# Patch embedding, head-mixing attention, recurrent scan and two mixture-of-experts layers

A Trainium2 kernel in raw Bass, and a series of changes to it. Each change is traced through the code, then its result is given.

The kernel runs 544 tokens (32 images of 17) as five row tiles of at most 119 rows, with each engine following its own instruction stream and semaphores ordering all sharing. PE writes transposes and matmuls into the eight banks of `ps`; ScalarE and VectorE drain them, and `evac_transposed` collects the transposed tokens in `xt` for the next matmuls. Each expert layer is driven by `periods`, while SP, in a loop of its own, loads weights into two alternating slots, ScalarE makes the rounded high parts and GpSimd makes the low parts of the weights. VectorE adds each expert's output into `h`, weighted by the routing result `comb`. Several buffers share SBUF bytes through stacks that are closed before the next group is allocated, so their lifetimes rest on the same semaphores.

## The inputs

The reference program's inputs, by name, type and shape:

~~~text
x: float32 [32, 3, 64, 64]
cls_tok: float32 [1, 1, 192]
L0_tok_W: float32 [192, 768]
L0_tok_b: float32 [192]
L0_attn_w_qkv: float32 [192, 576]
L0_attn_b_qkv: float32 [576]
L0_attn_w_l: float32 [12, 12]
L0_attn_b_l: float32 [12]
L0_attn_w_w: float32 [12, 12]
L0_attn_b_w: float32 [12]
L0_attn_w_proj: float32 [192, 192]
L0_attn_b_proj: float32 [192]
L0_ffn_norm_scale: float32 [192]
L0_ffn_gate_w: float32 [16, 192]
L0_ffn_gate_b: float32 [16]
L0_ffn_mlp1_w: float32 [16, 768, 192]
L0_ffn_mlp1_b: float32 [16, 768]
L0_ffn_mlp2_w: float32 [16, 192, 384]
L0_ffn_mlp2_b: float32 [16, 192]
L1_attn_Wb: float32 [192, 192]
L1_attn_bb: float32 [192]
L1_attn_Wd: float32 [192, 1]
L1_attn_bd: float32 [1]
L1_attn_Wi: float32 [192, 192]
L1_attn_bi: float32 [192]
L1_attn_gamma: float32 [192]
L1_attn_beta: float32 [192]
L1_ffn_router_w: float32 [192, 8]
L1_ffn_wi: float32 [8, 192, 768]
L1_ffn_wo: float32 [8, 768, 192]
~~~

## The kernel

This version passes the check below. Parts that the changes do not touch are left out, as marked.

~~~python
from contextlib import ExitStack
import concourse.bass as bass
from concourse import mybir
F32 = mybir.dt.float32
F32R = mybir.dt.float32r
BF16 = mybir.dt.bfloat16
ALU = mybir.AluOpType
ACT = mybir.ActivationFunctionType
AX_X = mybir.AxisListType.X
IMAGES, PATCHES, DIM = 32, 16, 192
SEQ = PATCHES + 1
TOKENS = IMAGES * SEQ
IMG_TILE = 7
TILE = IMG_TILE * SEQ
NTILES = -(-IMAGES // IMG_TILE)
TILE_IMGS = [min(IMG_TILE, IMAGES - IMG_TILE * i) for i in range(NTILES)]
ROWS = [n * SEQ for n in TILE_IMGS]
HALF = TOKENS // 2
KA, KB = 128, DIM - 128
PIX = 768
PIXC = PIX // 128
HEADS, HDIM = 12, 16
HG = HEADS // 2
HROWS = HG * SEQ
# ... lines 25 to 29 left out
NBLK = DIM // 3
LIMIT = 7.0
EPS = 1e-5
PI = 3.14159265358979
TWO_PI_HI = 6.28125
TWO_PI_LO = 2 * PI - TWO_PI_HI
MAGIC = 12582912.0
def layout(blocks):
    at, out = 0, {}
    for name, n in blocks:
        out[name] = (at, n)
        at += n
    return out, at
# ... lines 43 to 49 left out
RW, RW_COLS = layout([
    ("ind", TOKENS), ("tokb", DIM), ("ones", 128), ("bv", DIM), ("bp", DIM), ("bw", HEADS * SEQ),
    ("gb", E0), ("b2", DIM)])
def build(nc, xp, tokw, rows, pk1, pk2, w0, w1, out):
    ctx = ExitStack()
    with ctx:
        def sb(name, shape, dt=F32, stack=ctx):
            return stack.enter_context(nc.sbuf_tensor(name, shape, dt))
        def sem(name):
            return ctx.enter_context(nc.semaphore(name))
# ... lines 60 to 64 left out
        xw = sb("xw", [128, NTILES, DIM])
        xt = sb("xt", [128, 2, TOKENS])
        stats = sb("stats", [128, NTILES, 6])
        mv = sb("mv", [128, NTILES, 2])
        sd = sb("sd", [128, NTILES])
        rstd = sb("rstd", [128, NTILES])
        ssq = sb("ssq", [128, NTILES])
        gl = sb("gl", [128, NTILES, E0])
        gmax = sb("gmax", [128, NTILES])
        gsum = sb("gsum", [128, NTILES])
        grec = sb("grec", [128, NTILES])
        gexp = sb("gexp", [128, NTILES, E0])
        rank = sb("rank", [128, NTILES, E0])
        comb = sb("comb", [128, NTILES, E0])
        eps_t = sb("eps_t", [128, 1])
        hpi_t = sb("hpi_t", [128, 1])
        eps_col, half_pi_col = eps_t[:, 0:1], hpi_t[:, 0:1]
        comb_t = sb("comb_t", [16, NTILES, 128])
        b1x = sb("b1x", [128, E0 * 6])
        xa_hi = sb("xa_hi", [128, TOKENS], F32R)
        xa_lo = sb("xa_lo", [128, TOKENS], F32R)
        xb_hi = sb("xb_hi", [128, TOKENS], F32R)
        xb_hl = sb("xb_hl", [128, TOKENS], F32R)
        raw1 = [sb(f"raw1_{k}", [128, 2 * W1C]) for k in range(2)]
        raw2 = [sb(f"raw2_{k}", [128, W2C1]) for k in range(2)]
        w1_hi = [sb(f"w1_hi{k}", [128, 2 * W1C], F32R) for k in range(2)]
        w1_lo = [sb(f"w1_lo{k}", [128, 2 * W1C], F32R) for k in range(2)]
        early = ExitStack()
        pk1_sb = sb("pk1_sb", [128, PK1_COLS], stack=early)
        xp_sb = sb("xp_sb", [128, PIXC * TOKENS], stack=early)
        tokw_sb = sb("tokw_sb", [128, PIXC, DIM], stack=early)
        q_sb = sb("q_sb", [128, 2, TOKENS], stack=early)
        k_sb = sb("k_sb", [128, 2, TOKENS], stack=early)
        v_sb = sb("v_sb", [128, NTILES, DIM], stack=early)
        lg = sb("lg", [128, 4, HALF], stack=early)
# ... lines 100 to 103 left out
        wmix = sb("wmix", [128, 2, HG * 2, SEQ], stack=early)
        abd = [sb(f"abd{k}", [128, HEADS, TILE], stack=early) for k in range(2)]
        qg = sb("qg", [128, 2, IMAGES, HEADS * SEQ], stack=early)
        early.close()
        scan = ExitStack()
        bvec = sb("bvec", [128, 3, HALF], stack=scan)
        bsq = sb("bsq", [128, 3, HALF], stack=scan)
# ... lines 111 to 118 left out
        half_ang = sb("half_ang", [128, HALF], stack=scan)
        turns = sb("turns", [128, HALF], stack=scan)
        habs = sb("habs", [128, HALF], stack=scan)
        sin_h = sb("sin_h", [128, HALF], stack=scan)
        cos_h = sb("cos_h", [128, HALF], stack=scan)
        rmat = sb("rmat", [128, SEQ, 3, 4, IMAGES // 2], stack=scan)
        hs = sb("hs", [128, SEQ, 4, IMAGES // 2], stack=scan)
        prod = sb("prod", [128, 3, 4, IMAGES // 2], stack=scan)
        hz = sb("hz", [128, 3, TOKENS], stack=scan)
        scan.close()
        hid_hi = [sb(f"hid_hi{k}", [128, C1, TOKENS], F32R) for k in range(2)]
        hid_lo = [sb(f"hid_lo{k}", [128, C1, TOKENS], F32R) for k in range(2)]
        w2_hi = [sb(f"w2_hi{k}", [128, W2C1], F32R) for k in range(2)]
        w2_lo = [sb(f"w2_lo{k}", [128, W2C1], F32R) for k in range(2)]
        lin = sb("lin", [128, C0, TOKENS])
        cmp_a = sb("cmp_a", [128, NTILES, E0, E0], BF16)
        cmp_b = sb("cmp_b", [128, NTILES, E0, E0], BF16)
        glu = sb("glu", [128, C0, TOKENS])
        gact = sb("gact", [128, C0, TOKENS])
        aval = sb("aval", [128, C0, TOKENS])
        ps = ctx.enter_context(nc.psum_tensor("ps", [128, 8, 512], F32))
        def p1(name, r=128):
            a, n = PK1[name]
            return pk1_sb[0:r, a:a + n]
        def p2(name, r=128):
            a, n = PK2[name]
            return pk2_sb[0:r, a:a + n]
        def rw(name, r=1):
            a, n = RW[name]
            return rows_sb[0:r, a:a + n]
        def tile_cols(i):
            return slice(TILE * i, TILE * i + ROWS[i])
        tokw_in, rows_in, pk1_in, pk2_in, ident_in = (sem(n) for n in ("tokw_in", "rows_in", "pk1_in", "pk2_in", "ident_in"))
        xp_in = [sem(f"xp_in{i}") for i in range(NTILES)]
# ... lines 153 to 167 left out
        rt = [dict(mm=sem(f"rt{k}_mm"), step=sem(f"rt{k}_step"), shift=sem(f"rt{k}_shift"), exp=sem(f"rt{k}_exp"),
                   comb=sem(f"rt{k}_comb")) for k in range(2)]
        b1_ready, hx_ready = sem("b1_ready"), sem("hx_ready")
        ct_mm, ct_ready, b2_mm, base_ready = (sem(n) for n in ("ct_mm", "ct_ready", "b2_mm", "base_ready"))
        moe = [dict(raw1=[sem(f"m{k}_raw1_{j}") for j in range(2)], raw2=[sem(f"m{k}_raw2_{j}") for j in range(2)],
                    **{n: sem(f"m{k}_{n}") for n in ("w1_hi", "w1_lo", "w2_hi", "w2_lo", "up", "glu", "lin", "clamp",
                                                     "gact", "aval", "hid_hi", "hid_lo", "down", "y")})
               for k in range(2)]
        wall_mm, bvec_ready, dec_ready, inj_ready = (sem(n) for n in ("wall_mm", "bvec_ready", "dec_ready", "inj_ready"))
        nsq_ready, norm_ready, ang_ready, sin_ready, rot_step, scan_step, scan_done = (
            sem(n) for n in ("nsq_ready", "norm_ready", "ang_ready", "sin_ready", "rot_step", "scan_step", "scan_done"))
        base2_ready, hz_act, hz_dve, ht_mm, ht_ready, h3_ready = (
            sem(n) for n in ("base2_ready", "hz_act", "hz_dve", "ht_mm", "ht_ready", "h3_ready"))
        stored = sem("stored")
        LAYERS = [
            dict(E=E0, C=C0, W2=W2C0, dram=w0, s=moe[0]),
            dict(E=E1, C=C1, W2=W2C1, dram=w1, s=moe[1]),
        ]
        def periods(eng, n_experts, period):
            period(0, 0, 0, True, True, True)
            with eng.Fori(0, n_experts // 2 - 1) as i:
                period(2 * i + 1, 1, i, False, True, True)
                period(2 * i + 2, 0, i + 1, False, True, True)
            period(n_experts - 1, 1, n_experts // 2 - 1, False, True, False)
            period(n_experts, 0, n_experts // 2, False, False, False)
        block = ctx.enter_context(nc.Block())
        @block.sync
        def _(sp):
            sp.dma_start(tokw_sb[:], tokw.rearrange("p (c d) -> p c d", d=DIM)).then_inc(tokw_in, 16)
            for i in range(NTILES):
                cols = slice(PIXC * TILE * i, PIXC * (TILE * i + ROWS[i]))
                sp.dma_start(xp_sb[:, cols], xp[:, cols]).then_inc(xp_in[i], 16)
                if i == 0:
                    sp.dma_start(rows_sb[:], rows).then_inc(rows_in, 16)
            def load1(layer, dram, e, k):
                sp.dma_start(raw1[k][:], dram[bass.ds(e, 1), :, 0:2 * W1C].rearrange("a p c -> (a p) c"))\
                  .then_inc(layer["s"]["raw1"][k], 16)
            def load2(layer, dram, e, k):
                n = layer["W2"]
                sp.dma_start(raw2[k][:, 0:n], dram[bass.ds(e, 1), :, 2 * W1C:2 * W1C + n].rearrange("a p c -> (a p) c"))\
                  .then_inc(layer["s"]["raw2"][k], 16)
            for n, layer in enumerate(LAYERS):
                s = layer["s"]
                for k in range(2):
                    if n:
                        sp.wait_ge(LAYERS[0]["s"]["w1_hi"], 2 * (E0 - 1 + k))
                        sp.wait_ge(LAYERS[0]["s"]["w1_lo"], 2 * (E0 - 1 + k))
                    load1(layer, layer["dram"], k, k)
                    if n:
                        sp.wait_ge(LAYERS[0]["s"]["w2_hi"], E0 - 1 + k)
                        sp.wait_ge(LAYERS[0]["s"]["w2_lo"], E0 - 1 + k)
                    load2(layer, layer["dram"], k, k)
                with sp.Fori(0, layer["E"] // 2 - 1) as i:
                    for k in range(2):
                        sp.wait_ge(s["w1_hi"], 4 * i + 2 * k + 2)
# ... lines 223 to 231 left out
        @block.scalar
        def _(act):
            act.dma_start(ident[:], pk1[:, 0:128]).then_inc(ident_in, 16)
            act.dma_start(pk1_sb[:], pk1).then_inc(pk1_in, 16)
            act.dma_start(pk2_sb[:], pk2).then_inc(pk2_in, 16)
            def root(k):
                act.wait_ge(ln[k]["mean"], NTILES)
                act.wait_ge(cleared, 6)
                act.activation(sd[:], mv[:, :, 1], ACT.Sqrt, bias=eps_col).then_inc(ln[k]["sd"], 1)
            def evac_transposed(k, b0, n=KB):
                act.wait_ge(tr[k]["mm"], NTILES)
                act.activation(xt[:, 0, 0:4 * TILE].rearrange("p (t c) -> p t c", t=4),
                               ps[:, b0, :].rearrange("p (t c) -> p t c", t=4)[:, :, 0:TILE], ACT.Copy)\
                   .then_inc(tr[k]["act"], 1)
                act.activation(xt[:, 0, 4 * TILE:TOKENS], ps[:, b0 + 2, 0:ROWS[4]], ACT.Copy).then_inc(tr[k]["act"], 1)
                act.activation(xt[0:n, 1, 4 * TILE:TOKENS], ps[0:n, b0 + 2, 128:128 + ROWS[4]], ACT.Copy)\
                   .then_inc(tr[k]["act"], 1)
            def split_x(k, t):
                act.wait_ge(tr[t]["act"], 3)
                act.wait_ge(tr[t]["dve"], 1)
                act.activation(xa_hi[:], xt[:, 0, :], ACT.Copy).then_inc(xhi[k], 1)
                act.activation(xb_hi[:], xt[:, 1, :], ACT.Copy).then_inc(xhi[k], 1)
                act.activation(xb_hl[0:64, :], xt[0:64, 1, :], ACT.Copy).then_inc(xhi[k], 1)
            def split_w1(layer, e, k, pair, reused):
                s = layer["s"]
                act.wait_ge(s["raw1"][k], 16 * pair + 16)
                if reused:
                    act.wait_ge(s["up"], 6 * e - 6)
                for a in (0, W1C):
                    act.activation(w1_hi[k][:, a:a + W1C], raw1[k][:, a:a + W1C], ACT.Copy).then_inc(s["w1_hi"], 1)
            def split_w2(layer, e, k, pair, reused):
                s = layer["s"]
                act.wait_ge(s["raw2"][k], 16 * pair + 16)
                if reused:
                    act.wait_ge(s["down"], NTILES * e - NTILES)
                act.activation(w2_hi[k][:, 0:layer["W2"]], raw2[k][:, 0:layer["W2"]], ACT.Copy).then_inc(s["w2_hi"], 1)
            for i, r in enumerate(ROWS):
                act.wait_ge(tok_mm, i + 1)
                if i == 0:
                    act.wait_ge(cleared, 6)
                act.activation(h[0:r, i, :], ps[0:r, i, 0:DIM], ACT.Copy).then_inc(h0_ready, 1)
            root(0)
            evac_transposed(0, 5)
            act.wait_ge(pk1_in, 16)
            for c, K in ((0, KA), (1, KB)):
# ... lines 277 to 280 left out
            for g in range(HG):
                act.activation(qg[0:KB, 1, :, g * SEQ:(g + 1) * SEQ], q_sb[0:KB, 1, :].rearrange("p (b n) -> p b n", n=SEQ),
                               ACT.Copy, scale=p1("wl")[0:KB, HEADS + g:HEADS + g + 1]).then_inc(qg_act, 1)
            for i, r in enumerate(ROWS):
                act.wait_ge(v_mm, i + 1)
                act.activation(v_sb[0:r, i, :], ps[0:r, i, 0:DIM], ACT.Copy).then_inc(v_ready, 1)
            for n in range(5):
                if n < 4:
                    act.wait_ge(sc_mm, n + 1)
                    act.activation(lg[0:HROWS, n, :], ps[0:HROWS, n, 0:HALF], ACT.Identity,
                                   bias=p1("bl")[0:HROWS, n // 2:n // 2 + 1]).then_inc(lg_ready, 1)
                if n:
                    act.wait_ge(lg_shift, n)
                    act.activation(prob[0:HROWS, n - 1, :], lg[0:HROWS, n - 1, :], ACT.Exp).then_inc(exp_ready, 1)
            split_w1(LAYERS[0], 0, 0, 0, False)
            for i, r in enumerate(ROWS):
                act.wait_ge(av_mm, i + 1)
                act.activation(xw[0:r, i, :], ps[0:r, 6 + i % 2, 0:DIM], ACT.Copy).then_inc(o_ready, 1)
            evac_transposed(1, 0)
            root(1)
            for i, r in enumerate(ROWS):
                act.wait_ge(ln[1]["xn"], i + 1)
                act.activation(xw[0:r, i, :], xn[0:r, i, :], ACT.Square, accum_out=ssq[0:r, i:i + 1]).then_inc(ssq_ready, 1)
            act.wait_ge(ssq_ready, NTILES)
            act.activation(sd[:], ssq[:], ACT.Sqrt, bias=eps_col, scale=1.0 / DIM).then_inc(rms_sd, 1)
            evac_transposed(2, 0, 128)
            split_x(0, 2)
            def exps(k, E):
                act.wait_ge(rt[k]["shift"], 1)
                act.activation(gexp[:, :, 0:E], gexp[:, :, 0:E], ACT.Exp).then_inc(rt[k]["exp"], 1)
            def period0(p, k, pair, first, has_up, has_next):
                layer, s = LAYERS[0], moe[0]
                def linear(j):
                    act.wait_ge(s["up"], 6 * p + 2 * j + 2)
                    if not first:
                        act.wait_ge(s["aval"], C0 * p - C0 + j + 1)
                    slot = 2 * ((2 * j + 1) % 3)
                    act.activation(lin[:, j, :].rearrange("p (a b) -> p a b", a=2), ps[:, slot:slot + 2, 0:HALF],
                                   ACT.Identity, bias=b1x[:, bass.ds(6 * p + 3 + j, 1)]).then_inc(s["lin"], 1)
                def gated(j):
                    act.wait_ge(s["glu"], C0 * p + j + 1)
                    if not first:
                        act.wait_ge(s["aval"], C0 * p - C0 + j + 1)
                    act.activation(gact[:, j, :], glu[:, j, :], ACT.Gelu_apprx_sigmoid).then_inc(s["gact"], 1)
                def high(j):
                    act.wait_ge(s["aval"], C0 * p + j + 1)
                    if not first:
                        act.wait_ge(s["down"], NTILES * p - NTILES)
                    act.activation(hid_hi[k][:, j, :], aval[:, j, :], ACT.Copy).then_inc(s["hid_hi"], 1)
                if has_up:
                    linear(0)
                    gated(0)
                    linear(1)
                    gated(1)
                    high(0)
                    linear(2)
                    gated(2)
                    split_w2(layer, p, k, pair, not first)
                    high(1)
                    high(2)
                if has_next:
                    split_w1(layer, p + 1, 1 - k, pair + k, not first)
                if first:
                    exps(0, E0)
                    act.wait_ge(ct_mm, NTILES)
                    act.activation(comb_t[:, 0:4, 0:TILE], ps[0:E0, 7, :].rearrange("p (t c) -> p t c", t=4)[:, :, 0:TILE],
                                   ACT.Copy).then_inc(ct_ready, 1)
                    act.activation(comb_t[:, 4, 0:ROWS[4]], ps[0:E0, 6, 0:ROWS[4]], ACT.Copy).then_inc(ct_ready, 1)
            periods(act, E0, period0)
            root(2)
            evac_transposed(3, 5)
            split_w1(LAYERS[1], 0, 0, 0, False)
            halves = "p (b t) -> p b t"
            for c in range(3):
                act.wait_ge(wall_mm, c + 1)
                act.activation(bvec[:, c, :], ps[:, c, 0:HALF], ACT.Identity, bias=p2("ball")[:, c:c + 1])\
                   .then_inc(bvec_ready, 1)
            act.wait_ge(wall_mm, 4)
            act.activation(dec[:], ps[:, 6, 0:HALF], ACT.Sigmoid, bias=p2("ball")[:, 6:7]).then_inc(dec_ready, 1)
            act.wait_ge(nsq_ready, 1)
            act.activation(norm[:], norm[:], ACT.Sqrt).then_inc(norm_ready, 1)
            for c in range(3):
                act.wait_ge(wall_mm, 5 + c)
                act.activation(rmat[:, :, c, 3, :].rearrange("p t b -> p b t"),
                               ps[:, 3 + c, 0:HALF].rearrange(halves, t=SEQ), ACT.Identity,
                               bias=p2("ball")[:, 3 + c:4 + c]).then_inc(inj_ready, 1)
            act.wait_ge(ang_ready, 2)
            act.activation(sin_h[:], half_ang[:], ACT.Sin).then_inc(sin_ready, 1)
            act.activation(cos_h[:], habs[:], ACT.Sin, scale=-1.0, bias=half_pi_col).then_inc(sin_ready, 1)
            act.wait_ge(scan_done, 1)
            act.wait_ge(hx_ready, NTILES + 1)
            for c in range(3):
                act.activation(hz[0:64, c, 0:HALF].rearrange(halves, t=SEQ),
                               hs[0:64, :, c, :].rearrange("p t b -> p b t"), ACT.Copy).then_inc(hz_act, 1)
            for i, r in enumerate(ROWS):
                act.wait_ge(ht_mm, i + 1)
                act.activation(xw[0:r, i, :].rearrange("p (b c) -> p c b", c=3),
                               ps[0:r, i, 0:DIM].rearrange("p (c b) -> p c b", c=3), ACT.Copy).then_inc(ht_ready, 1)
            root(3)
            root(4)
            evac_transposed(4, 5, 128)
            split_x(1, 4)
            exps(1, E1)
            def period1(p, k, pair, first, has_up, has_next):
                layer, s = LAYERS[1], moe[1]
                for j in range(C1 if has_up else 0):
                    act.wait_ge(s["up"], 6 * p + j + 1)
                    if j == 0 and not first:
                        act.wait_ge(s["down"], NTILES * p - NTILES)
                    slot = 2 * (j % 3)
                    act.activation(hid_hi[k][:, j, :].rearrange("p (a b) -> p a b", a=2), ps[:, slot:slot + 2, 0:HALF],
                                   ACT.Relu).then_inc(s["hid_hi"], 1)
                    if j == 3:
                        split_w2(layer, p, k, pair, not first)
                if has_next:
                    split_w1(layer, p + 1, 1 - k, pair + k, not first)
            periods(act, E1, period1)
        @block.gpsimd
        def _(pool):
            pool.memset(eps_t[:], EPS).then_inc(cleared, 1)
            pool.memset(hpi_t[:], PI / 2).then_inc(cleared, 1)
            pool.memset(h[:], 0.0).then_inc(cleared, 1)
            pool.memset(mv[:], 1.0).then_inc(cleared, 1)
            pool.memset(ssq[:], 1.0).then_inc(cleared, 1)
            pool.memset(gl[:], 0.0).then_inc(cleared, 1)
            def low_w1(layer, e, k, pair, reused):
                s = layer["s"]
                if reused:
                    pool.wait_ge(s["up"], 6 * e - 6)
                for n, a in enumerate((0, W1C)):
                    pool.wait_ge(s["w1_hi"], 2 * e + n + 1)
                    pool.tensor_tensor(w1_lo[k][:, a:a + W1C], raw1[k][:, a:a + W1C], w1_hi[k][:, a:a + W1C].bitcast(F32),
                                       ALU.subtract).then_inc(s["w1_lo"], 1)
            def low_w2(layer, e, k, pair, reused):
                s, n = layer["s"], layer["W2"]
                if reused:
                    pool.wait_ge(s["down"], NTILES * e - NTILES)
                pool.wait_ge(s["w2_hi"], e + 1)
                pool.tensor_tensor(w2_lo[k][:, 0:n], raw2[k][:, 0:n], w2_hi[k][:, 0:n].bitcast(F32), ALU.subtract)\
                    .then_inc(s["w2_lo"], 1)
            def make_period(layer):
                def period(p, k, pair, first, has_up, has_next):
                    if has_up:
                        low_w2(layer, p, k, pair, not first)
                    if has_next:
                        low_w1(layer, p + 1, 1 - k, pair + k, not first)
                return period
            low_w1(LAYERS[0], 0, 0, 0, False)
            pool.wait_ge(ln[1]["xn"], NTILES)
            for i, r in enumerate(ROWS):
                pool.tensor_tensor(h[0:r, i, :], h[0:r, i, :], xn[0:r, i, :], ALU.add).then_inc(hx_ready, 1)
            periods(pool, E0, make_period(LAYERS[0]))
            low_w1(LAYERS[1], 0, 0, 0, False)
            pool.wait_ge(tr[3]["mm"], NTILES)
            pool.memset(hz[:], 0.0).then_inc(hx_ready, 1)
            pool.wait_ge(ln[2]["xn"], NTILES)
            for i, r in enumerate(ROWS):
                pool.tensor_tensor(h[0:r, i, :], h[0:r, i, :], xn[0:r, i, :], ALU.add).then_inc(hx_ready, 1)
                pool.wait_ge(hx_ready, NTILES + 2 + i)
                pool.tensor_tensor(h[0:r, i, :], h[0:r, i, :], p2("beta", r), ALU.add).then_inc(base2_ready, 1)
            periods(pool, E1, make_period(LAYERS[1]))
        @block.vector
        def _(dve):
            def layer_norm(k, src, ready):
# ... lines 445 to 453 left out
                dve.wait_ge(s["rs"], 1)
                dst = xw if k == 3 else xn
                for i, r in enumerate(ROWS):
                    dve.tensor_scalar(dst[0:r, i, :], src[0:r, i, :], mv[0:r, i, 0:1], rstd[0:r, i:i + 1], ALU.subtract,
                                      ALU.mult).then_inc(s["xn"], 1)
            def evac_transposed(k, b0, n=KB):
                dve.wait_ge(tr[k]["mm"], NTILES)
                dve.tensor_copy(xt[0:n, 1, 0:4 * TILE].rearrange("p (t c) -> p t c", t=4),
                                ps[0:n, b0 + 1, :].rearrange("p (t c) -> p t c", t=4)[:, :, 0:TILE]).then_inc(tr[k]["dve"], 1)
            def split_x(k):
                dve.wait_ge(xhi[k], 1)
                dve.tensor_tensor(xa_lo[:], xt[:, 0, :], xa_hi[:].bitcast(F32), ALU.subtract).then_inc(xlo[k], 1)
                dve.wait_ge(xhi[k], 2)
                dve.tensor_tensor(xb_hl[64:128, :], xt[64:128, 1, :], xb_hi[64:128, :].bitcast(F32), ALU.subtract)\
                   .then_inc(xlo[k], 1)
            def route(k, E, top, on_probs):
                s, n = rt[k], [0]
                def step(ins):
                    n[0] += 1
                    ins.then_inc(s["step"], 1)
                    dve.wait_ge(s["step"], n[0])
                g, x = gl[:, :, 0:E], gexp[:, :, 0:E]
                a, b = cmp_a[:, :, 0:E, 0:E], cmp_b[:, :, 0:E, 0:E]
                over = [128, NTILES, E]
                dve.wait_ge(s["mm"], NTILES)
                bank = ps[:, 6, 0:NTILES * E].rearrange("p (t e) -> p t e", e=E)
                step(dve.tensor_copy(gl[0:TILE, 0:4, 0:E], bank[0:TILE, 0:4, :]))
                step(dve.tensor_copy(gl[0:ROWS[4], 4, 0:E], bank[0:ROWS[4], 4, :]))
                step(dve.tensor_reduce(gmax[:], g, AX_X, ALU.max))
                dve.tensor_tensor(x, g, gmax[:].unsqueeze(2).to_broadcast(over), ALU.subtract).then_inc(s["shift"], 1)
                dve.wait_ge(s["exp"], 1)
                def normalize(v):
                    step(dve.tensor_reduce(gsum[:], v, AX_X, ALU.add))
                    step(dve.reciprocal(grec[:], gsum[:]))
# ... lines 488 to 501 left out
                last = dve.scalar_tensor_tensor(c, rank[:, :, 0:E], float(top), x, ALU.is_lt, ALU.mult)
                if not on_probs:
                    step(last)
                    normalize(c)
                    last = dve.tensor_tensor(c, c, grec[:].unsqueeze(2).to_broadcast(over), ALU.mult)
                last.then_inc(s["comb"], 1)
            layer_norm(0, h, lambda i: dve.wait_ge(h0_ready, i + 1))
            evac_transposed(0, 5)
            dve.wait_ge(pk1_in, 16)
            delta = p1("delta", HROWS).unsqueeze(1).to_broadcast([HROWS, 2 * HEADS, SEQ])
# ... lines 512 to 570 left out
            def add_expert(s, p, k, i):
                r = ROWS[i]
                dve.wait_ge(s["down"], NTILES * p - NTILES + i + 1)
                dve.wait_ge(s["y"], NTILES * p - NTILES + i)
                bank = 6 + (NTILES * (1 - k) + i) % 2
                dve.scalar_tensor_tensor(h[0:r, i, :], ps[0:r, bank, 0:DIM], comb[0:r, i, bass.ds(p - 1, 1)],
                                         h[0:r, i, :], ALU.mult, ALU.add).then_inc(s["y"], 1)
            def period0(p, k, pair, first, has_up, has_next):
                s = moe[0]
                def gate(j):
                    dve.wait_ge(s["up"], 6 * p + 2 * j + 1)
                    if not first:
                        dve.wait_ge(s["gact"], C0 * p - C0 + j + 1)
                    slot = 2 * ((2 * j) % 3)
                    dve.tensor_scalar(glu[:, j, :].rearrange("p (a b) -> p a b", a=2), ps[:, slot:slot + 2, 0:HALF],
                                      b1x[:, bass.ds(6 * p + j, 1)], LIMIT, ALU.add, ALU.min).then_inc(s["glu"], 1)
                def value(j):
                    dve.wait_ge(s["lin"], C0 * p + j + 1)
                    dve.tensor_scalar(lin[:, j, :], lin[:, j, :], 1.0 + LIMIT, 1.0 - LIMIT, ALU.min, ALU.max)\
                       .then_inc(s["clamp"], 1)
                    dve.wait_ge(s["clamp"], C0 * p + j + 1)
                    dve.wait_ge(s["gact"], C0 * p + j + 1)
                    if not first:
                        dve.wait_ge(s["hid_lo"], C0 * p - C0 + j + 1)
                    dve.tensor_tensor(aval[:, j, :], gact[:, j, :], lin[:, j, :], ALU.mult).then_inc(s["aval"], 1)
                def low(j):
                    dve.wait_ge(s["hid_hi"], C0 * p + j + 1)
                    if not first:
                        dve.wait_ge(s["down"], NTILES * p - NTILES)
                    dve.tensor_tensor(hid_lo[k][:, j, :], aval[:, j, :], hid_hi[k][:, j, :].bitcast(F32), ALU.subtract)\
                       .then_inc(s["hid_lo"], 1)
                def add(i):
                    if not first:
                        add_expert(s, p, k, i)
                if has_up:
                    gate(0)
                    gate(1)
                    value(0)
                    gate(2)
                    low(0)
                    value(1)
                add(0)
                if has_up:
                    low(1)
                    value(2)
                add(1)
                add(2)
                if has_up:
                    low(2)
                add(3)
                add(4)
                if first:
                    route(0, E0, TOPK, False)
                    for i, r in enumerate(ROWS):
                        dve.wait_ge(b2_mm, i + 1)
                        dve.wait_ge(hx_ready, i + 1)
                        dve.tensor_tensor(h[0:r, i, :], ps[0:r, 6 + i % 2, 0:DIM], h[0:r, i, :], ALU.add)\
                           .then_inc(base_ready, 1)
                    dve.wait_ge(rt[0]["comb"], 1)
                    dve.wait_ge(base_ready, NTILES)
            dve.wait_ge(b1_ready, 2)
            periods(dve, E0, period0)
            layer_norm(2, h, lambda i: dve.wait_ge(moe[0]["y"], NTILES * (E0 - 1) + i + 1))
            evac_transposed(3, 5)
            n = [0]
            def step(ins):
                n[0] += 1
                ins.then_inc(rot_step, 1)
                dve.wait_ge(rot_step, n[0])
# ... lines 640 to 670 left out
            def entry(o, c):
                return rmat[:, :, o, c, :].rearrange("p t b -> p b t")
            def by_image(ap):
                return ap.rearrange("p (b t) -> p b t", t=SEQ)
# ... lines 675 to 682 left out
            def scan_link(ins):
                m[0] += 1
                ins.then_inc(scan_step, 1)
                dve.wait_ge(scan_step, m[0])
# ... lines 687 to 693 left out
            dve.wait_ge(scan_done, 1)
            dve.wait_ge(hx_ready, NTILES + 1)
            for c in range(3):
                dve.tensor_copy(by_image(hz[64:128, c, HALF:TOKENS]), hs[64:128, :, c, :].rearrange("p t b -> p b t"))\
# ... lines 698 to 710 left out
            dve.wait_ge(rt[1]["comb"], 1)
            def period1(p, k, pair, first, has_up, has_next):
                s = moe[1]
                for j in range(C1):
# ... lines 715 to 728 left out
        def _(pe):
            def transposes(k, src, ready, b0, twice):
                for i, r in enumerate(ROWS):
                    ready(i)
                    b, c = (b0, 128 * i) if i < 4 else (b0 + 2, 0)
                    pe.transpose(ps[:, b, c:c + r], src[0:r, i, 0:128], ident[0:r, 0:r])
                    b, c = (b0 + 1, 128 * i) if i < 4 else (b0 + 2, 128)
                    ins = pe.transpose(ps[0:KB, b, c:c + r], src[0:r, i, 128:DIM], ident[0:r, 0:r])
                    if twice:
                        ins = pe.matmul(ps[KB:128, b, c:c + r], src[0:r, i, 128:DIM], ident[0:r, 0:r], start=True,
                                        stop=True, skip_group_check=True)
                    ins.then_inc(tr[k]["mm"], 1)
            def xt_ready(k):
                pe.wait_ge(tr[k]["act"], 3)
                pe.wait_ge(tr[k]["dve"], 1)
            def group(dst, pairs):
                for n, (a, b) in enumerate(pairs):
                    ins = pe.matmul(dst, a, b, start=(n == 0), stop=(n == len(pairs) - 1), skip_group_check=True)
                return ins
# ... lines 748 to 754 left out
            pe.wait_ge(ident_in, 16)
            transposes(0, xn, lambda i: pe.wait_ge(ln[0]["xn"], i + 1), 5, False)
            xt_ready(0)
            pe.wait_ge(pk1_in, 16)
            for n, (c, which) in enumerate(((0, 0), (0, 1), (1, 0), (1, 1))):
                K = (KA, KB)[c]
# ... lines 761 to 767 left out
            for i, r in enumerate(ROWS):
                pe.wait_ge(q_ready, (1, 1, 1, 1, 2)[i])
                pe.wait_ge(k_ready, (0, 0, 1, 1, 1)[i]) if i >= 2 else None
                group(ps[0:r, i, 0:DIM], [
                    (rw("ones")[:, 0:r], rw("bv")),
                    (xt[0:KA, 0, tile_cols(i)], p1("wqkv_a")[:, 2 * DIM:3 * DIM]),
                    (xt[0:KB, 1, tile_cols(i)], p1("wqkv_b", KB)[:, 2 * DIM:3 * DIM])]).then_inc(v_mm, 1)
            pe.wait_ge(v_ready, 4)
            pe.wait_ge(k_ready, 2)
# ... lines 777 to 789 left out
            def mix(i):
                r = ROWS[i]
                pe.wait_ge(prob_ready, 4)
                if i >= 2:
                    pe.wait_ge(abd_ready, i - 1)
                pairs = [(rw("ones")[:, 0:r], rw("bw"))]
                for hf in range(2):
                    both = prob[0:HROWS, 2 * hf:2 * hf + 2, :].rearrange("p a b -> p (a b)")
                    pairs.append((both[:, tile_cols(i)], wmix[0:HROWS, hf].rearrange("p g n -> p (g n)")))
                group(ps[0:r, 4 + i % 2, 0:HEADS * SEQ], pairs).then_inc(mix_mm, 1)
            def attend(i):
                r = ROWS[i]
                pe.wait_ge(abd_ready, i + 1)
                if i >= 2:
                    pe.wait_ge(o_ready, i - 1)
                for g in range(HEADS):
                    ins = pe.matmul(ps[0:r, 6 + i % 2, g * HDIM:(g + 1) * HDIM], abd[i % 2][0:r, g, 0:r],
                                    v_sb[0:r, i, g * HDIM:(g + 1) * HDIM], start=True, stop=True, skip_group_check=True)
                ins.then_inc(av_mm, 1)
            mix(0)
            for i in range(NTILES):
                if i + 1 < NTILES:
                    mix(i + 1)
                attend(i)
            transposes(1, xw, lambda i: pe.wait_ge(o_ready, i + 1), 0, False)
            xt_ready(1)
            for i, r in enumerate(ROWS):
                group(ps[0:r, 3 + i, 0:DIM], [
                    (rw("ones")[:, 0:r], rw("bp")),
                    (xt[0:KA, 0, tile_cols(i)], p1("wp_a")),
                    (xt[0:KB, 1, tile_cols(i)], p1("wp_b", KB))]).then_inc(proj_mm, 1)
            transposes(2, xw, lambda i: pe.wait_ge(t_ready, i + 1), 0, True)
            xt_ready(2)
            pe.wait_ge(pk2_in, 16)
            pe.wait_ge(h1_ready, NTILES)
            for i, r in enumerate(ROWS):
                group(ps[0:r, 6, i * E0:(i + 1) * E0], [
                    (rw("ones")[:, 0:r], rw("gb")),
                    (xt[0:KA, 0, tile_cols(i)], p2("gate_a")),
                    (xt[0:KB, 1, tile_cols(i)], p2("gate_b", KB))]).then_inc(rt[0]["mm"], 1)
            def up(layer, p, k, first):
                s = layer["s"]
# ... lines 832 to 867 left out
            def x_split(k):
                pe.wait_ge(xhi[k], 3)
                pe.wait_ge(xlo[k], 2)
            def make_period(layer, after_first):
                def period(p, k, pair, first, has_up, has_next):
                    if has_up:
                        up(layer, p, k, first)
                    if first:
                        after_first()
                    else:
                        down(layer, p, k)
                return period
            def bias_rows():
                pe.wait_ge(rt[0]["comb"], 1)
                for i, r in enumerate(ROWS):
                    b, c = (7, 128 * i) if i < 4 else (6, 0)
                    pe.transpose(ps[0:E0, b, c:c + r], comb[0:r, i, :], ident[0:r, 0:r]).then_inc(ct_mm, 1)
                pe.wait_ge(ct_ready, 2)
                for i, r in enumerate(ROWS):
                    if i >= 2:
                        pe.wait_ge(base_ready, i - 1)
                    pe.matmul(ps[0:r, 6 + i % 2, 0:DIM], comb_t[:, i, 0:r], rw("b2", E0), start=True, stop=True)\
                      .then_inc(b2_mm, 1)
                pe.wait_ge(base_ready, NTILES)
            x_split(0)
            periods(pe, E0, make_period(LAYERS[0], bias_rows))
            transposes(3, xn, lambda i: pe.wait_ge(ln[2]["xn"], i + 1), 5, False)
            xt_ready(3)
            for n in (0, 1, 2, 6, 3, 4, 5):
# ... lines 897 to 903 left out
            pe.wait_ge(hz_dve, 3)
            pe.wait_ge(hx_ready, NTILES + 1)
            pe.wait_ge(inj_ready, 3)
            for i, r in enumerate(ROWS):
# ... lines 908 to 910 left out
                ins.then_inc(ht_mm, 1)
            transposes(4, xn, lambda i: pe.wait_ge(ln[4]["xn"], i + 1), 5, True)
            xt_ready(4)
            for i, r in enumerate(ROWS):
                group(ps[0:r, 6, i * E1:(i + 1) * E1], [
                    (xt[0:KA, 0, tile_cols(i)], p2("rout_a")),
                    (xt[0:KB, 1, tile_cols(i)], p2("rout_b", KB))]).then_inc(rt[1]["mm"], 1)
            x_split(1)
            def combined():
                pe.wait_ge(rt[1]["comb"], 1)
            periods(pe, E1, make_period(LAYERS[1], combined))
def lay_out(a):
    import numpy as np
    def ab(w):
        second = np.zeros((128, w.shape[1]), w.dtype)
        second[0:KB] = w[KA:DIM]
        return w[0:KA], second
    def pack(where, cols, parts, n=128):
        out = np.zeros((n, cols), np.float32)
        for name, (at, width) in where.items():
            p = parts[name]
            out[0:p.shape[0], at:at + width] = p
        return out
# ... lines 934 to 961 left out
    def comps(w):
        return w.reshape(-1, NBLK, 3).transpose(0, 2, 1).reshape(-1, DIM)
# ... lines 964 to 970 left out
    def tri(n):
        return np.broadcast_to(np.tril(np.ones((n, n), np.float32), -1).reshape(1, n * n), (128, n * n))
    def every_row(v):
        return np.broadcast_to(v[None], (128, DIM))
# ... lines 975 to 979 left out
    def expert_blocks(first, second):
        E, C = first.shape[0], second.shape[1] // 128
        tail = first[:, KA:DIM]
        second = second.reshape(E, C, 128, DIM).transpose(0, 2, 1, 3).reshape(E, 128, C * DIM)
        return np.concatenate([first[:, 0:KA], np.concatenate([tail, tail], axis=1), second], axis=2)
# ... lines 985 to 988 left out
def kernel(**inputs):
# ... lines 990 to 994 left out
    for name, v in lay_out({k: np.asarray(v) for k, v in inputs.items()}).items():
        v = np.ascontiguousarray(v)
        arrays[f"in_{name}"] = v
        args.append(nc.dram_tensor(f"in_{name}", v.shape, mybir.dt.from_np(v.dtype), kind="ExternalInput").ap())
    args.append(nc.dram_tensor("out_rows", (TOKENS, DIM), F32, kind="ExternalOutput").ap())
# ... lines 1000 to 1003 left out
~~~

## The check

Each version is built for the chip and then run in the instruction-level simulator with its race detector on. The run must end, and the outputs must be finite and agree with the reference within bounds. A version can fail by a data race (a PSUM bank conflict among them), a semaphore race, a deadlock, NaN or inf, wrong values, a read of memory that it has not written, or a refusal by the build. The simulator fills memory that was never written with NaN and refuses most reads of bytes that still belong to an earlier tile.

## Change 1, to the kernel above

~~~diff
--- before.py
+++ after.py
@@ -303,11 +303,16 @@
                 act.activation(xw[0:r, i, :], xn[0:r, i, :], ACT.Square, accum_out=ssq[0:r, i:i + 1]).then_inc(ssq_ready, 1)
             act.wait_ge(ssq_ready, NTILES)
             act.activation(sd[:], ssq[:], ACT.Sqrt, bias=eps_col, scale=1.0 / DIM).then_inc(rms_sd, 1)
-            evac_transposed(2, 0, 128)
+            evac_transposed(2, 0)
             split_x(0, 2)
             def exps(k, E):
                 act.wait_ge(rt[k]["shift"], 1)
                 act.activation(gexp[:, :, 0:E], gexp[:, :, 0:E], ACT.Exp).then_inc(rt[k]["exp"], 1)
+            exps(0, E0)
+            act.wait_ge(ct_mm, NTILES)
+            act.activation(comb_t[:, 0:4, 0:TILE], ps[0:E0, 7, :].rearrange("p (t c) -> p t c", t=4)[:, :, 0:TILE],
+                           ACT.Copy).then_inc(ct_ready, 1)
+            act.activation(comb_t[:, 4, 0:ROWS[4]], ps[0:E0, 6, 0:ROWS[4]], ACT.Copy).then_inc(ct_ready, 1)
             def period0(p, k, pair, first, has_up, has_next):
                 layer, s = LAYERS[0], moe[0]
                 def linear(j):
@@ -324,7 +329,9 @@
                     act.activation(gact[:, j, :], glu[:, j, :], ACT.Gelu_apprx_sigmoid).then_inc(s["gact"], 1)
                 def high(j):
                     act.wait_ge(s["aval"], C0 * p + j + 1)
-                    if not first:
+                    if isinstance(p, int) and p < 2:
+                        pass
+                    else:
                         act.wait_ge(s["down"], NTILES * p - NTILES)
                     act.activation(hid_hi[k][:, j, :], aval[:, j, :], ACT.Copy).then_inc(s["hid_hi"], 1)
                 if has_up:
@@ -335,17 +342,11 @@
                     high(0)
                     linear(2)
                     gated(2)
-                    split_w2(layer, p, k, pair, not first)
+                    split_w2(layer, p, k, pair, not first and not (isinstance(p, int) and p < 2))
                     high(1)
                     high(2)
                 if has_next:
                     split_w1(layer, p + 1, 1 - k, pair + k, not first)
-                if first:
-                    exps(0, E0)
-                    act.wait_ge(ct_mm, NTILES)
-                    act.activation(comb_t[:, 0:4, 0:TILE], ps[0:E0, 7, :].rearrange("p (t c) -> p t c", t=4)[:, :, 0:TILE],
-                                   ACT.Copy).then_inc(ct_ready, 1)
-                    act.activation(comb_t[:, 4, 0:ROWS[4]], ps[0:E0, 6, 0:ROWS[4]], ACT.Copy).then_inc(ct_ready, 1)
             periods(act, E0, period0)
             root(2)
             evac_transposed(3, 5)
~~~

The change calls ScalarE's `evac_transposed(2, 0)` with the default row count, moves `exps(0, E0)` and the `comb_t` copies ahead of the layer-0 periods, and puts a test for integer `p` below 2 on two `down` waits, which drops none, since the only such `p` is 0. Two things are to be checked: whether `xt[64:128, 1, 4 * TILE:TOKENS]` holds current data when `split_x` reads it, and whether `rt[0]["shift"]` can be reached before ScalarE enters `period0`.

`TILE` is 119, so `4 * TILE:TOKENS` is columns 476 to 543. ScalarE's third copy in `evac_transposed` fills these columns of `xt[0:n, 1, ...]`; VectorE's `tensor_copy` stops before column 476. With the default `n=KB` the copy covers rows 0 to 63, and so did the calls `evac_transposed(0, 5)` and `evac_transposed(1, 0)`. PE's `transposes(2, ..., True)` puts a second copy into `ps[KB:128, 2, 128:196]`, but this call leaves it in PSUM. `tr[2]["act"]` still gets three increments, so the waits in `split_x` pass, and `act.activation(xb_hi[:], xt[:, 1, :], ACT.Copy)` reads all 128 rows, 64 of them unwritten in the last 68 columns.

`rt[0]["shift"]` is raised inside `route`, which VectorE calls for layer 0 at the end of its first `period0`. Earlier in that period, `value(0)` waits for `lin` >= 1. That increment comes from ScalarE's `linear(0)`, now queued behind `exps(0, E0)`, which waits for `shift`: a closed circle.

`split_x(0, 2)` stands before `exps(0, E0)` on ScalarE, so the unwritten rows of `xt` are met first.

Verdict: it reads memory that it has not written, or goes out of bounds.

Result: the version read memory that it had not written, or went out of bounds.

~~~text
RuntimeError: Attempt to read data for sbuf tensor xt (id: 12) accessed memory that's partially uninitialized
~~~

## Change 2, to the kernel above

~~~diff
--- before.py
+++ after.py
@@ -131,8 +131,10 @@
         w2_hi = [sb(f"w2_hi{k}", [128, W2C1], F32R) for k in range(2)]
         w2_lo = [sb(f"w2_lo{k}", [128, W2C1], F32R) for k in range(2)]
         lin = sb("lin", [128, C0, TOKENS])
-        cmp_a = sb("cmp_a", [128, NTILES, E0, E0], BF16)
-        cmp_b = sb("cmp_b", [128, NTILES, E0, E0], BF16)
+        routers = ExitStack()
+        cmp_a = sb("cmp_a", [128, NTILES, E0, E0], stack=routers)
+        cmp_b = sb("cmp_b", [128, NTILES, E0, E0], stack=routers)
+        routers.close()
         glu = sb("glu", [128, C0, TOKENS])
         gact = sb("gact", [128, C0, TOKENS])
         aval = sb("aval", [128, C0, TOKENS])
@@ -368,7 +370,6 @@
             act.activation(sin_h[:], half_ang[:], ACT.Sin).then_inc(sin_ready, 1)
             act.activation(cos_h[:], habs[:], ACT.Sin, scale=-1.0, bias=half_pi_col).then_inc(sin_ready, 1)
             act.wait_ge(scan_done, 1)
-            act.wait_ge(hx_ready, NTILES + 1)
             for c in range(3):
                 act.activation(hz[0:64, c, 0:HALF].rearrange(halves, t=SEQ),
                                hs[0:64, :, c, :].rearrange("p t b -> p b t"), ACT.Copy).then_inc(hz_act, 1)
~~~

The change makes `cmp_a` and `cmp_b` float32 in a stack closed before `glu`, `gact` and `aval` are allocated, and drops ScalarE's `hx_ready` wait before its `hz` copies. Two things are to be checked: whether no access to `glu`, `gact` or `aval` conflicts with `route` using `cmp_a` and `cmp_b`, and whether GpSimd's memset of `hz` is ordered before ScalarE's writes to `hz`.

`route` takes `a` and `b` from `cmp_a` and `cmp_b` and runs on VectorE at the end of the first `period0`. Ahead of it, at `p` = 0, `value(2)` waits for `gact` >= 3, which covers ScalarE's three reads of `glu` and writes of `gact`. `low(2)` waits for `hid_hi` >= 3, which covers its three reads of `aval`. Afterwards `dve.wait_ge(rt[0]["comb"], 1)` precedes the next `gate(0)`, and ScalarE's next `gact` write waits for that gate's `glu` count. The last layer-0 expert has the same `gact` and `hid_hi` waits, so the shared bytes change hands in order.

`pool.memset(hz[:], 0.0)` covers all of `hz` and raises `hx_ready` from 5 to 6. It follows `low_w1(LAYERS[1], 0, 0, 0, False)` and a wait for `tr[3]["mm"]` >= 5. ScalarE's own `tr[3]["mm"]` wait therefore marks when the memset may start, not its end. ScalarE's copies into `hz[0:64, c, 0:HALF]` now have only the wait for `scan_done` >= 1 directly before them. VectorE tests `hx_ready` against `NTILES + 1` after its own `scan_done` wait, and its earlier printed waits on `hx_ready` ask for at most 5, so `scan_done` does not stand for the memset. The two writes of `hz` are unordered, and zeros can land on scan results.

Verdict: it fails with a data race.

Result: the version failed with a data race.

~~~text
RaceCondition: Single-core race (core 0)
WRITE(hz) without proper synchronization with prior op WRITE(hz) which is Pool instruction #67, but this WRITE is only synchronized with Pool instructions through #64.
Prior Instruction I-814 :  PL Memset wait:S[tr3_mm]>=5 out=[dt.float32@hz_set:[[1632, 128], [1, 1632]]] mode=Const constant=0  update:S[hx_ready]++1
Current Instruction I-553 : ACT Activation wait:S[scan_done]>=1 out=[dt.float32@hz_set:[[1632, 64], [1, 272]]] in=[dt.float32@hs_set:[[1088, 64], [1, 16], [64, 17]], 0, 1, 0] func=ActivationFunctionType.Copy  update:S[hz_act]++1
~~~

## Change 3, to the kernel above

~~~diff
--- before.py
+++ after.py
@@ -185,9 +185,11 @@
         ]
         def periods(eng, n_experts, period):
             period(0, 0, 0, True, True, True)
-            with eng.Fori(0, n_experts // 2 - 1) as i:
-                period(2 * i + 1, 1, i, False, True, True)
+            period(1, 1, 0, False, True, True)
+            with eng.Fori(0, n_experts // 2 - 2) as i:
                 period(2 * i + 2, 0, i + 1, False, True, True)
+                period(2 * i + 3, 1, i + 1, False, True, True)
+            period(n_experts - 2, 0, n_experts // 2 - 1, False, True, True)
             period(n_experts - 1, 1, n_experts // 2 - 1, False, True, False)
             period(n_experts, 0, n_experts // 2, False, False, False)
         block = ctx.enter_context(nc.Block())
~~~

The change unrolls period 1 ahead of the loop in `periods` and period `n_experts - 2` after it, shifting the loop body by one and shortening it by one iteration. Two things are to be checked: whether every expert is still visited once, in order, with the `k` and `pair` that the `raw1` and `raw2` loads use, and whether the waits in `period(1, 1, 0, ...)` remain valid with constant `p`.

Write n for `n_experts`. The calls take `p` = 0 and 1, then `2 * i + 2` and `2 * i + 3` for `i` up to n/2 - 3, which is 2 to n - 3, then n - 2, n - 1 and n. `k` is 0 on even `p` and 1 on odd `p`, and `pair` is `p` // 2 throughout. At `p` = 1, `split_w1(layer, p + 1, 1 - k, pair + k, not first)` names expert 2, slot 0, pair 1 and waits for `raw1[0]` >= 32, the second load of that slot. Two `w1_hi` increments per expert still meet SP's wait for `4 * i + 2 * k + 2`. Period n - 2 keeps `has_next` True, so expert n - 1 gets its weights.

With `p` = 1, the reuse waits ask for `down` >= 5 - 5 = 0, and slot 1 of `hid_hi` and `w2_hi` is indeed on its first use in that layer, as it was before the change. The split for expert 2 waits for `up` >= 6, expert 0's six groups. `add_expert` waits for `down` >= i + 1 and `y` >= i, and reads bank 6 + i % 2, scaled by column 0 of `comb`. `bass.ds` already receives plain integers at `p` = 0 and n, and every printed wait is computed from `p`, `k` and `pair`, so it keeps its value.

Verdict: it passes the check.

Result: the version passed the check.
